# A change to a kernel

A Trainium2 kernel in Tile. Each change is traced through the code before it is run; then its result is given, and at the end why.

## The inputs

The reference program's inputs, by name, type and shape:

~~~text
L0_attn_hidden_states: float32 [2, 1024, 256]
L0_attn_Wqkv_w: float32 [4096, 256]
L0_attn_Wqkv_b: float32 [4096]
L0_attn_lambda_q1: float32 [128]
L0_attn_lambda_k1: float32 [128]
L0_attn_lambda_q2: float32 [128]
L0_attn_lambda_k2: float32 [128]
L0_attn_subln_w: float32 [256]
L0_attn_out_w: float32 [256, 2048]
L0_attn_out_b: float32 [256]
L0_ffn_W1: float32 [1024, 256]
L0_ffn_W2: float32 [256, 1024]
L0_ffn_W3: float32 [1024, 256]
L1_attn_Wq: float32 [256, 256]
L1_attn_bq: float32 [256]
L1_attn_Wk: float32 [256, 256]
L1_attn_bk: float32 [256]
L1_attn_Wv: float32 [256, 256]
L1_attn_bv: float32 [256]
L1_attn_Wo: float32 [256, 256]
L1_attn_bo: float32 [256]
L1_ffn_w12: float32 [8, 256, 256]
L1_ffn_w3: float32 [8, 256, 128]
L1_ffn_router_w: float32 [8, 256]
L1_ffn_expert_bias: float32 [8]
L1_ffn_sw1: float32 [1024, 256]
L1_ffn_sw2: float32 [1024, 256]
L1_ffn_sw3: float32 [256, 1024]
~~~

## The kernel

This version passes the check below. Parts that the changes do not touch are left out, as marked.

~~~python
import math
from collections import deque
from contextlib import ExitStack
from functools import partial
import concourse.bass as bass
import concourse.tile as tile
from concourse import mybir
from concourse.masks import make_identity
from concourse._compat import with_exitstack
F32 = mybir.dt.float32
F32R = mybir.dt.float32r
U32 = mybir.dt.uint32
BF16 = mybir.dt.bfloat16
AF = mybir.ActivationFunctionType
ALU = mybir.AluOpType
AX = mybir.AxisListType
PSUM = bass.MemoryType.PSUM
P = 128
B, S, D = 2, 1024, 256
NT = B * S
NCH = NT // P
NB = NT // 512
CB = S // P
EPS = 1e-5
NEG = -1.0e30
G = 4
HD = 128
LAMBDA_INIT = 0.8 - 0.6 * math.exp(-0.3 * 1)
QSCALE = HD ** -0.5
FF = 1024
NF = FF // P
NH, DH = 16, 16
NTL = 2
RD = 4 * DH
RS = 126
RM = RS + 2
HQ = 4
E = 8
NS = 2 * NT // P + E - 1
def spread(main, *others):
    n = len(main)
    done = [0] * len(others)
    for i, step in enumerate(main):
        step()
        for j, o in enumerate(others):
            want = (i + 1) * len(o) // n
            while done[j] < want:
                o[done[j]]()
                done[j] += 1
@with_exitstack
def block_kernel(ctx: ExitStack, tc: tile.TileContext, t: dict, out: bass.AP):
    nc = tc.nc
    const = ctx.enter_context(tc.tile_pool(name="const", bufs=1))
    xpool = ctx.enter_context(tc.tile_pool(name="xpool", bufs=1))
    xtp = ctx.enter_context(tc.tile_pool(name="xtp", bufs=4))
    small = ctx.enter_context(tc.tile_pool(name="small", bufs=4))
    wf = ctx.enter_context(tc.tile_pool(name="wf", bufs=1))
    psum = {}
    def banks(stack, name, wide, tags):
        pool = stack.enter_context(tc.tile_pool(name=name, bufs=1, space=PSUM))
        psum.update(pool=pool, wide=wide, bank=(8 - 2 * wide) // len(tags))
        psum.update(tags=tags, next=0)
    def ps_wide(name):
        return psum["pool"].tile([P, 2, 512], F32, tag="s", name=name, bufs=psum["wide"])
    def ps_bank(name, tag=None):
        if tag is None:
            tag = psum["tags"][psum["next"] % len(psum["tags"])]
            psum["next"] += 1
        return psum["pool"].tile([P, 512], F32, tag=tag, name=name, bufs=psum["bank"])
    xs = [xpool.tile([P, D], F32, tag=f"x{c}", name=f"x{c}") for c in range(NCH)]
    def load_x(chunks):
        for c in chunks:
            nc.sync.dma_start(out=xs[c], in_=t["x"][c * P : (c + 1) * P, :])
    load_x(range(4))
    ctx.enter_context(tc.manual_schedule(engines={mybir.EngineType.PE}))
    ident = const.tile([P, P], F32, tag="ident", name="ident")
    make_identity(nc, ident)
    mask_qk = const.tile([P, P], F32, tag="mask_qk", name="mask_qk")
# ... lines 79 to 83 left out
    mask_kq = const.tile([P, P], F32, tag="mask_kq", name="mask_kq")
# ... lines 85 to 89 left out
    neg_half = const.tile([P, 2], F32, tag="neg_half", name="neg_half")
    nc.gpsimd.memset(neg_half, -0.5)
    def load(pool, shape, src, name, tag=None, bufs=None):
        w = pool.tile(shape, F32, tag=tag or name, name=name, bufs=bufs)
        nc.sync.dma_start(out=w, in_=src)
        return w
    def rsqrt(dst, src, scale, n):
        nc.gpsimd.tensor_scalar(dst, src, scale, EPS, ALU.mult, ALU.add)
        nc.gpsimd.tensor_tensor(dst, dst, neg_half[:, :n], ALU.pow)
    def layernorm(xc, dst=None):
        st = small.tile([P, 6], F32, tag="ln_st", name="ln_st")
        nc.vector.bn_stats(st, xc)
        mv = small.tile([P, 2], F32, tag="ln_mv", name="ln_mv")
        nc.vector.bn_aggr(mv, st)
        rs = small.tile([P, 1], F32, tag="ln_rs", name="ln_rs")
        rsqrt(rs, mv[:, 1:2], 1.0, 1)
        nc.vector.tensor_scalar(
            xc if dst is None else dst, xc, mv[:, 0:1], rs, ALU.subtract, ALU.mult
        )
    def transposed(blk):
        xt = xtp.tile([P, 2, 512], F32, tag="xt", name=f"xt{blk}")
        pt = ps_wide("pxt")
        for kc in range(2):
# ... lines 113 to 121 left out
    def project(dst, w, cols, xt):
        for kc in range(2):
            nc.tensor.matmul(
                dst, lhsT=w[:, kc, cols], rhs=xt[:, kc, :], start=kc == 0, stop=kc == 1
            )
    l0 = ExitStack()
    banks(l0, "ps0", 2, ["po", "m"])
    wgp = l0.enter_context(tc.tile_pool(name="wgp", bufs=2))
    l0c = l0.enter_context(tc.tile_pool(name="l0c", bufs=1))
    qkv = l0.enter_context(tc.tile_pool(name="qkv", bufs=2))
    wk = l0.enter_context(tc.tile_pool(name="wk", bufs=2))
    def load_group(g, queue=nc.sync):
        wg = wgp.tile([P, 2, 1024], F32, tag="wg", name=f"wg{g}")
        queue.dma_start(out=wg, in_=t["wqkv"][g])
        return wg
# ... lines 137 to 148 left out
    bqs = l0c.tile([P, 16], F32, tag="bqs", name="bqs")
    nc.vector.tensor_scalar(bqs, bqk[:, :16], QSCALE, None, ALU.mult)
    lprod = l0c.tile([P, 2, HD], F32, tag="lprod", name="lprod")
    nc.vector.tensor_tensor(lprod, lam4[:, 0:2, :], lam4[:, 2:4, :], ALU.mult)
    lsum = l0c.tile([P, 2], F32, tag="lsum", name="lsum")
    nc.vector.tensor_reduce(lsum, lprod, AX.X, ALU.add)
    lexp = l0c.tile([P, 2], F32, tag="lexp", name="lexp")
    nc.scalar.activation(lexp, lsum, AF.Exp)
    neglam = l0c.tile([P, 1], F32, tag="neglam", name="neglam")
# ... lines 158 to 167 left out
    def hadamard_w2():
        raw = qkv.tile([P, NF, D], F32, tag="w", name="w2raw")
        nc.sync.dma_start(out=raw, in_=t["w2"].rearrange("(c p) n -> p c n", p=P))
        tmp = qkv.tile([P, NF, D], F32, tag="w", name="w2tmp")
        dst = wf.tile([P, NF, D], F32, tag="wc", name="w2h")
        def step(f2):
            pw = ps_bank("pw2", "m")
            for i in range(2):
                nc.tensor.matmul(
                    pw[:, i * D : (i + 1) * D], lhsT=had, rhs=raw[:, 2 * f2 + i, :],
                    start=True, stop=True,
                )
            nc.scalar.copy(
                tmp[:, 2 * f2 : 2 * f2 + 2, :].rearrange("p c n -> p (c n)"), pw
            )
            if f2 == NF // 2 - 1:
                butterflies()
        def butterflies():
            src, to = tmp, dst
            for h in (1, 2, 4):
                sv = src.rearrange("p (a two h) n -> p a two (h n)", two=2, h=h)
                tv = to.rearrange("p (a two h) n -> p a two (h n)", two=2, h=h)
                nc.gpsimd.tensor_tensor(tv[:, :, 0], sv[:, :, 0], sv[:, :, 1], ALU.add)
                nc.gpsimd.tensor_tensor(tv[:, :, 1], sv[:, :, 0], sv[:, :, 1], ALU.subtract)
                src, to = to, src
        return dst, [partial(step, f2) for f2 in range(NF // 2)]
    def l0_block(g, b):
        blk = dict(g=g, b=b, q=[[None, None], [None, None]], k=[None, None], v=[None, None])
        def q_step(n, hh, m):
            if m == 0:
                blk["q"][n][hh] = qkv.tile(
                    [P, 2, 512], F32, tag=f"q{n}", name=f"q{g}{b}{n}{hh}", bufs=(4, 2)[n]
                )
            i = 2 * hh + m
            pq = ps_bank("pq", "m")
            project(pq, wgs[g], bass.ts(i, P), xts[2 * b + n])
            nc.scalar.activation(
                blk["q"][n][hh][:, m, :], pq, AF.Identity,
                bias=bqs[:, 4 * g + i : 4 * g + i + 1], scale=QSCALE,
            )
        def k_step(n, m):
            if m == 0:
                blk["k"][n] = qkv.tile([P, 2, 512], F32, tag=f"k{n}", name=f"k{g}{b}{n}", bufs=2 - n)
            pk = ps_bank("pk", "m")
            project(pk, wgs[g], bass.ds(512 + m * P, P), xts[2 * b + n])
            j = 16 + 2 * g + m
            nc.vector.tensor_scalar(
                blk["k"][n][:, m, :], pk, bqk[:, j : j + 1], None, ALU.add
            )
        def v_step(n, half):
            if half == 0:
                blk["v"][n] = qkv.tile([P, 4, D], F32, tag=f"v{n}", name=f"v{g}{b}{n}", bufs=2 - n)
# ... lines 220 to 229 left out
            )
        def half(n):
            return [
                partial(q_step, n, 0, 0), partial(k_step, n, 0), partial(q_step, n, 0, 1),
                partial(k_step, n, 1), partial(v_step, n, 0), partial(q_step, n, 1, 0),
                partial(q_step, n, 1, 1), partial(v_step, n, 1),
            ]
        blk["steps"] = [half(0), half(1)]
        return blk
    def l0_step(blk, qi, hh, pair):
# ... lines 240 to 243 left out
        ssum = small.tile([P, 2], F32, tag="ssum", name="ssum")
        def scores(m):
            sc = ps_wide("sc")
            scf = sc.rearrange("p a n -> p (a n)")
            for k0 in range(0, w, 512):
                k1 = min(k0 + 512, w)
                nc.tensor.matmul(
                    scf[:, k0:k1], lhsT=blk["q"][n][hh][:, m, bass.ts(qi % 4, P)],
                    rhs=blk["k"][k0 // 512][:, m, : k1 - k0], start=True, stop=True,
                )
            nc.vector.tensor_tensor(
                scf[:, w - P : w], scf[:, w - P : w], mask_qk, ALU.add
            )
            nm = small.tile([P, 1], F32, tag="nm", name="nm")
            nc.vector.tensor_reduce(nm, scf[:, :w], AX.X, ALU.max, negate=True)
            e = wk.tile([P, S], F32, tag=f"e{m}", name=f"e{m}", bufs=3 - m)
            nc.scalar.activation(
                e[:, :w], scf[:, :w], AF.Exp, bias=nm, accum_out=ssum[:, m : m + 1]
            )
            hold["e"].append(e)
            if m == 1:
                es = hold["e"]
                rr = small.tile([P, 2], F32, tag="rr", name="rr")
                nc.vector.reciprocal(rr, ssum)
                cf = small.tile([P, 1], F32, tag="cf", name="cf")
                nc.vector.tensor_scalar(
                    cf, ssum[:, 0:1], neglam, rr[:, 1:2], ALU.mult, ALU.mult
                )
                nc.vector.tensor_copy(pair["r1"][:, hh : hh + 1], rr[:, 0:1])
                nc.vector.scalar_tensor_tensor(
                    es[0][:, :w], es[1][:, :w], cf, es[0][:, :w], ALU.mult, ALU.add
                )
        def turn(half):
# ... lines 277 to 280 left out
            if half == 0:
                hold["pT"] = wk.tile([P, S], F32, tag="pT", name="pT")
# ... lines 283 to 291 left out
        def values():
            if hh == 0:
                pair["po"] = ps_bank("po", "po")
            po = pair["po"]
            for kc in range(qi + 1):
                nc.tensor.matmul(
                    po[:, hh * D : (hh + 1) * D], lhsT=hold["pT"][:, bass.ts(kc, P)],
                    rhs=blk["v"][kc // 4][:, kc % 4, :], start=kc == 0, stop=kc == qi,
                )
            if hh == 1:
                norm()
        def norm():
            po, r1 = pair["po"], pair["r1"]
            ss = small.tile([P, 2], F32, tag="ss", name="ss")
            sq = wk.tile([P, D], F32, tag="sq", name="sq", bufs=1)
# ... lines 307 to 311 left out
            rs = small.tile([P, 2], F32, tag="rs", name="rs")
            rsqrt(rs, ss, 1.0 / D, 2)
            nc.gpsimd.tensor_tensor(rs, rs, r1, ALU.mult)
            on = pair["on"] = wk.tile([P, 4, P], F32, tag="on", name="on")
# ... lines 316 to 321 left out
    def l0_out(blk, qi, pair):
        g, c = blk["g"], blk["b"] * CB + qi
        def turn():
            pt = ps_bank("pot", "m")
            for i in range(4):
                nc.tensor.transpose(pt[:, bass.ts(i, P)], pair["on"][:, i, :], ident)
            oT = pair["oT"] = wk.tile([P, 4, P], F32, tag="oT", name="oT")
            nc.scalar.copy(oT.rearrange("p c n -> p (c n)"), pt)
        def product():
            py = ps_bank("py", "m")
            for i in range(4):
                nc.tensor.matmul(
                    py[:, :D], lhsT=pair["oT"][:, i, :], rhs=outw[:, 4 * g + i, :],
                    start=i == 0, stop=i == 3,
                )
            nc.vector.tensor_tensor(xs[c], xs[c], py[:, :D], ALU.add)
            if g == G - 1:
                layernorm(xs[c])
        return turn, product
    def gated(sgs, hT, wa, cols_a, wb, cols_b, xt):
        def step(f):
            pg = ps_wide("pg")
            project(pg[:, 0, :], wa, cols_a(f), xt)
            project(pg[:, 1, :], wb, cols_b(f), xt)
            sg = sgs()
            nc.scalar.activation(sg, pg[:, 0, :], AF.Sigmoid)
            nc.vector.tensor_tensor(sg, sg, pg[:, 0, :], ALU.mult)
            nc.vector.tensor_tensor(hT(f), sg, pg[:, 1, :], ALU.mult)
        return [partial(step, f) for f in range(NF)]
    def f0_down(blk, hT):
        def step(c):
            po = ps_bank("pd")
            for f in range(NF):
                nc.tensor.matmul(
                    po[:, :D], lhsT=hT(f)[:, bass.ts(c, P)], rhs=w2h[:, f, :],
                    start=f == 0, stop=f == NF - 1,
                )
            xc = xs[4 * blk + c]
            nc.vector.tensor_tensor(xc, xc, po[:, :D], ALU.add)
            layernorm(xc)
        return [partial(step, c) for c in range(4)]
    blocks = [l0_block(g, b) for g in range(G) for b in range(B)]
    def turn_x(blk):
        xts[blk] = transposed(blk)
        for c in range(4 * blk, 4 * blk + 4):
            nc.gpsimd.tensor_tensor(xs[c], xs[c], outb, ALU.add)
    turn_x(0)
    for step in blocks[0]["steps"][0]:
        step()
    turn_x(1)
    fill = deque()
    for i, blk in enumerate(blocks):
        fill.extend(blk["steps"][1])
        if i + 1 < len(blocks):
            fill.extend(blocks[i + 1]["steps"][0])
    flow = deque()
    outs = deque()
    def l0_round(scores, beside):
        none = lambda *a: None, lambda: None, None
        turn, values, ended = flow.popleft() if len(flow) == 2 or not scores else none
        product = None
        turn(0)
        if scores:
            scores(0)
        turn(1)
        if outs and outs[0] is None:
            outs.popleft()
            pair_turn, product = outs.popleft()
            pair_turn()
        elif outs:
            outs.appendleft(None)
        if beside:
            beside.popleft()()
        if scores:
            scores(1)
# ... lines 397 to 399 left out
        if ended:
            outs.append(ended)
    for i, blk in enumerate(blocks):
        g, b = blk["g"], blk["b"]
        if b == 0 and g + 1 < G:
            wgs.append(load_group(g + 1))
        if i == 0:
            w2h, hadamard = hadamard_w2()
        for qi in range(CB):
            if i == 0 and qi == 3:
                turn_x(2)
            if i == 0 and qi == 6:
                turn_x(3)
            pair = {"r1": small.tile([P, 2], F32, tag="r1", name="r1", bufs=6)}
            for hh in range(2):
                scores, turn, values = l0_step(blk, qi, hh, pair)
                if i == 1 and hadamard:
                    hadamard.pop(0)()
                l0_round(scores, fill)
                flow.append((turn, values, l0_out(blk, qi, pair) if hh else None))
    xt = transposed(0)
    h0 = [qkv.tile([P, NF // 2, 512], F32, tag="w", name=f"h0{i}") for i in range(2)]
    f0 = deque(
        gated(
            lambda: wk.tile([P, S], F32, tag="e1", name="sg")[:, :512],
            lambda f: h0[f // 4][:, f % 4, :], w1, lambda f: bass.ts(f, P),
            w3, lambda f: bass.ts(f, P), xt,
        )
    )
    while flow:
        l0_round(None, f0)
    flow.extend([(lambda half: None, lambda: None, None)] * 4)
    while outs:
        l0_round(None, f0)
    while f0:
        f0.popleft()()
    for step in f0_down(0, lambda f: h0[f // 4][:, f % 4, :]):
        step()
    l0.close()
    wl = ctx.enter_context(tc.tile_pool(name="wl", bufs=1))
# ... lines 440 to 451 left out
    big = ctx.enter_context(tc.tile_pool(name="big", bufs=1))
    def hidden(i):
        return big.tile([P, NF, 512], F32, tag=f"big{i % 3}", name="hidden")
    banks(ctx, "ps1", 3, ["po", "m"])
    rt = ctx.enter_context(tc.tile_pool(name="rt", bufs=1))
    chosen = rt.tile([P, 2, NCH, E], F32, tag="chosen", name="chosen")
    used = rt.tile([P, NCH, E], F32, tag="used", name="used")
    share = rt.tile([P, 2, NCH], F32, tag="share", name="share")
    slot = rt.tile([P, 2, NCH], U32, tag="slot", name="slot")
    wrow = rt.tile([P, NS], U32, tag="wrow", name="wrow")
    ones = rt.tile([P, P], F32, tag="ones", name="ones")
    nc.gpsimd.memset(ones, 1.0)
    earlier = rt.tile([P, P], F32, tag="earlier", name="earlier")
    nc.gpsimd.affine_select(
        out=earlier, in_=ones, compare_op=ALU.is_ge, fill=0.0, base=-1,
        pattern=[[1, P]], channel_multiplier=-1,
    )
    steps = rt.tile([P, NS], F32, tag="steps", name="steps")
    nc.gpsimd.iota(
        steps, pattern=[[P, NS]], base=0, channel_multiplier=0,
        allow_small_or_imprecise_dtypes=True,
    )
    lane = rt.tile([P, 1], F32, tag="lane", name="lane")
    nc.gpsimd.iota(
        lane, pattern=[[0, 1]], base=0, channel_multiplier=1,
        allow_small_or_imprecise_dtypes=True,
    )
    mid = ExitStack()
    l1c = mid.enter_context(tc.tile_pool(name="l1c", bufs=1))
    w1p = mid.enter_context(tc.tile_pool(name="w1p", bufs=2))
    identb = l1c.tile([P, P], BF16, tag="identb", name="identb")
    nc.vector.tensor_copy(identb, ident)
    maskb = l1c.tile([P, 2, P], BF16, tag="maskb", name="maskb")
    nc.vector.tensor_copy(maskb[:, 0, :], mask_qk)
    nc.vector.tensor_copy(maskb[:, 1, :], mask_kq)
    va = l1c.tile([P, CB, NH, 32], F32, tag="va", name="va")
    nc.gpsimd.memset(va, 0.0)
    nc.gpsimd.memset(va[:, :, :, DH : DH + 1], 1.0)
    al = l1c.tile([P, S], F32, tag="al", name="al")
    nc.gpsimd.iota(
        al, pattern=[[1, S]], base=-(S - 1), channel_multiplier=0,
        allow_small_or_imprecise_dtypes=True,
    )
    nc.gpsimd.tensor_scalar(al, al, slope, None, ALU.mult)
    alh = w1p.tile([P, S], F32R, tag="pe", name="alh", bufs=5)
    nc.scalar.activation(alh, al, AF.Identity, scale=sgn[:, 0:1])
    nc.gpsimd.tensor_scalar(al, al, sgn[:, 1:2], None, ALU.mult)
    nc.gpsimd.tensor_tensor(al.bitcast(F32R), al, alh.bitcast(F32), ALU.add)
    xg = tc.dram_tile([NS * P, D], F32, name="xg")
    yg = tc.dram_tile([NS * P, D], F32, name="yg")
    zero = l1c.tile([P, D], F32, tag="zero", name="zero")
    nc.gpsimd.memset(zero, 0.0)
    cleared = [
        nc.sync.dma_start(out=xg[j * P : (j + 1) * P, :], in_=zero) for j in range(NS)
    ]
    def temp(name):
        return w1p.tile([P, 2, 512], F32, tag="pe", name=name, bufs=5)
    def half_temp():
        return temp("sg")[:, 0, :]
    def f0_gated(blk, to):
        xt = transposed(blk)
        hT = hidden(blk - 1)
        to.append(lambda f: hT[:, f, :])
        return gated(
            half_temp, to[-1],
            w1, lambda f: bass.ts(f, P), w3, lambda f: bass.ts(f, P), xt,
        )
    def l1_begin(b, xt2):
        def turn(n):
            xt2.append(transposed(2 * b + n))
            for c in range(4 * n, 4 * n + 4):
                nc.gpsimd.tensor_tensor(xs[b * CB + c], xs[b * CB + c], bo1, ALU.add)
        return [partial(turn, n) for n in range(2)]
    NQ = NH // HQ
    def l1_values(xt2):
        def step(n):
            pv = ps_wide("pv1").rearrange("p a (b n) -> p (a b) n", b=2)
            for c in range(4):
                for kc in range(2):
                    nc.tensor.matmul(
                        pv[:, c, :], lhsT=xt2[n][:, kc, bass.ts(c, P)],
                        rhs=wv[:, kc, :], start=kc == 0, stop=kc == 1,
                    )
            for c in range(4):
                nc.vector.tensor_tensor(
                    va[:, 4 * n + c, :, :DH],
                    pv[:, c, :].rearrange("p (h e) -> p h e", e=DH),
                    bv1.rearrange("p (h e) -> p h e", e=DH),
                    ALU.add,
                )
        return [partial(step, n) for n in range(2)]
    def l1_project(tl, xt2, qk):
        def side(i, n):
            w, bias = ((wq, bq1), (wkk, bk1))[i]
            if n == 0:
                qk.append(w1p.tile([P, 2, S], F32R, tag=f"hl{i}", name=f"hl{i}", bufs=1))
            hi, lo = (qk[i][:, e, n * 512 : (n + 1) * 512] for e in range(2))
            pq = ps_bank("pq1", "m")
            project(pq, w, bass.ts(tl, P), xt2[n])
            nc.scalar.activation(hi, pq, AF.Identity, bias=bias[:, tl : tl + 1])
            nc.vector.scalar_tensor_tensor(
                lo, pq, bias[:, tl : tl + 1], hi.bitcast(F32), ALU.add, ALU.subtract
            )
        return [partial(side, i, n) for i in range(2) for n in range(2)]
    parts = [None] * 4
    def l1_parts(i):
        pool = big if i else l1c
        parts[i] = pool.tile([P, 2, 2, S], F32R, tag=f"big{i - 1}", name=f"qk{i}")
        for e in range(2):
            for r, v in ((RD, 1.0 - e), (RD + 32, 1.0 * e)):
                nc.gpsimd.memset(parts[i][r : r + 32, e, :, :].bitcast(F32), v)
    def l1_stack(u, qk):
        def head(h):
            n = HQ * (u % NQ) + h
            r = slice(DH * (n % 8), DH * (n % 8) + DH)
            j = h % 2
            to_ = parts[2 * (u % 2) + h // 2]
            q, k = (a.bitcast(F32) for a in qk)
            for i, to, rows, src in (
                (0, 0, 32, q[r, 0:1].to_broadcast([DH, 2, S])),
                (0, 32, 32, q[r, 1:2].to_broadcast([DH, 2, S])),
                (1, 0, 32, k[r]), (1, 32, 32, k[r]),
                (1, RD, 2, al[2 * n : 2 * n + 2]),
            ):
                nc.sync.dma_start(
                    out=to_[to : to + rows, i, j, :].bitcast(F32), in_=src
                )
        return [partial(head, h) for h in range(HQ)]
    def l1_maxima(u):
        mx = small.tile([P, CB, HQ], F32, tag="mx", name="mx", bufs=2)
        mp = small.tile([P, 2, HQ, 2, 4], F32, tag="mp", name="mp", bufs=2)
        def chunk(qi, k0, p, halves):
            w = (qi + 1) * P
            k1 = min(k0 + 512, w)
            sc = ps_wide("sm")
            st = parts[2 * (u % 2) + p]
            for j in range(2):
                nc.tensor.matmul(
                    sc[:, j, : k1 - k0], lhsT=st[:RS, 0, j, bass.ts(qi, P)],
                    rhs=st[:RS, 1, j, k0:k1], start=True, stop=k1 < w,
                )
                if k1 == w:
                    nc.tensor.matmul(
                        sc[:, j, k1 - k0 - P : k1 - k0], lhsT=identb, rhs=maskb[:, 0, :],
                        start=False, stop=True,
                    )
            to = mx[:, qi, 2 * p : 2 * p + 2]
            if w > 512:
                to = small.tile([P, 2], F32, tag=f"mx{k0}", name="mxp")
                halves.append(to)
            nc.vector.tensor_reduce(
                to.unsqueeze(2), sc[:, :, : k1 - k0], AX.X, ALU.max, negate=True
            )
            if len(halves) == 2:
                nc.vector.tensor_tensor(
                    mx[:, qi, 2 * p : 2 * p + 2], halves[0], halves[1], ALU.min
                )
        def split(half):
            m = mx[:, 4 * half : 4 * half + 4, :].rearrange("p i h -> p h i")
            hi, lo = mp[:, half, :, 0, :], mp[:, half, :, 1, :]
            nc.vector.tensor_copy(hi.bitcast(F32R), m)
            nc.vector.tensor_tensor(lo, m, hi, ALU.subtract)
        def turn(half):
            pm = ps_bank("pm", "m")
            nc.tensor.transpose(
                pm[:32, :P], mp[:, half].rearrange("p h e i -> p (h e i)"), ident
            )
            mT = w1p.tile([32, P], F32, tag="mT", name="mT")
            nc.scalar.copy(mT, pm[:32, :P])
            for h in range(HQ):
                nc.sync.dma_start(
                    out=parts[2 * (u % 2) + h // 2][
                        RS:RM, 0, h % 2, half * 512 : (half + 1) * 512
                    ].bitcast(F32),
                    in_=mT[8 * h : 8 * h + 8, :],
                )
        out = []
        for half in (1, 0):
            steps = []
            for qi in range(4 * half, 4 * half + 4):
                halves = [], []
                for k0 in reversed(range(0, (qi + 1) * P, 512)):
                    steps += [partial(chunk, qi, k0, p, halves[p]) for p in range(2)]
            out += [steps, partial(split, half), partial(turn, half)]
        return out
    def l1_attend(u):
        hold = {}
        def scores(qb, kc, p, pes):
            q0 = max(kc * P, qb * 512)
            w = (qb + 1) * 512 - q0
            sc = ps_wide("sk")
            st = parts[2 * (u % 2) + p]
            for j in range(2):
                nc.tensor.matmul(
                    sc[:, j, :w], lhsT=st[:RM, 1, j, bass.ts(kc, P)],
                    rhs=st[:RM, 0, j, q0 : q0 + w], start=True, stop=kc < 4 * qb,
                )
                if kc >= 4 * qb:
                    nc.tensor.matmul(
                        sc[:, j, :P], lhsT=identb, rhs=maskb[:, 1, :], start=False, stop=True
                    )
            pe = temp("pe")
            nc.scalar.activation(pe[:, :, :w], sc[:, :, :w], AF.Exp, scale=DH ** -0.5)
            pes.append((w, pe))
        def values(qb, kc, pes):
            if kc == 0:
                hold["po"] = ps_bank("po1", "po")
            for h in range(HQ):
                w, pe = pes[h // 2]
                nc.tensor.matmul(
                    hold["po"][32 * h : 32 * h + 32, 512 - w :],
                    lhsT=va[:, kc, HQ * (u % NQ) + h, :], rhs=pe[:, h % 2, :w],
                    start=kc == 0, stop=kc == 4 * qb + 3,
                )
            if kc == 4 * qb + 3:
                if qb == 1:
                    hold["oT"] = w1p.tile([P, 2, 512], F32, tag="oT1", name="oT1", bufs=1)
                nc.scalar.copy(hold["oT"][:, qb, :], hold["po"])
                extra.append(partial(out, qb))
        def out(qb):
            pt = ps_bank("pt1", "m")
            for i in range(4):
                nc.tensor.transpose(
                    pt[:, bass.ts(i, P)], hold["oT"][:, qb, bass.ts(i, P)], ident
                )
            pv = pt.rearrange("p (a e) -> p a e", e=32)
            rd = small.tile([P, 16, 1], F32, tag="rd", name="rd")
            nc.vector.reciprocal(rd, pv[:, :, DH : DH + 1])
            c0 = HQ * (u % NQ) * DH
            for i in range(4):
                nc.vector.tensor_tensor(
                    osb[:, 4 * qb + i, c0 : c0 + 64].rearrange("p (j e) -> p j e", e=DH),
                    pv[:, 4 * i : 4 * i + 4, :DH],
                    rd[:, 4 * i : 4 * i + 4, :].to_broadcast([P, 4, DH]),
                    ALU.mult,
                )
        groups = []
        for qb in (1, 0):
            for kc in range(4 * qb + 4):
                pes = []
                groups.append(
                    (partial(scores, qb, kc, 0, pes), partial(scores, qb, kc, 1, pes),
                     partial(values, qb, kc, pes))
                )
        return groups
    def l1_out(b):
        hold = {}
        def turn(n):
            pt = ps_wide("pto").rearrange("p a n -> p (a n)")
            for i in range(4):
                for kc in range(2):
                    nc.tensor.transpose(
                        pt[:, (2 * i + kc) * P : (2 * i + kc + 1) * P],
                        osb[:, 4 * n + i, bass.ts(kc, P)], ident,
                    )
            to = temp("aT").rearrange("p a n -> p (a n)")
            hold["aT"] = to.rearrange("p (i c n) -> p i c n", i=4, c=2)
            nc.scalar.copy(to[:, :512], pt[:, :512])
            nc.vector.tensor_copy(to[:, 512:], pt[:, 512:])
        def product(n):
            py = ps_wide("py1").rearrange("p a (b n) -> p (a b) n", b=2)
            for i in range(4):
                for kc in range(2):
                    nc.tensor.matmul(
                        py[:, i, :], lhsT=hold["aT"][:, i, kc, :], rhs=wo[:, kc, :],
                        start=kc == 0, stop=kc == 1,
                    )
            for i in range(4):
                xc = xs[b * CB + 4 * n + i]
                nc.vector.tensor_tensor(xc, xc, py[:, i, :], ALU.add)
                layernorm(xc)
        return [partial(f, n) for n in (1, 0) for f in (turn, product)]
    NU = B * NQ
    xt2 = [[], []]
    qk = [[] for _ in range(NU // 2)]
    hs = [None]
    for blk in range(1, NB):
        main = f0_gated(blk, hs)
        beside = []
        if blk > 1:
            beside.append(f0_down(blk - 1, hs[blk - 1]))
        if blk > 1:
            l1_parts(blk - 2)
        if blk == 3:
            beside.append(
                l1_begin(0, xt2[0]) + l1_project(0, xt2[0], qk[0])
                + l1_stack(0, qk[0])
            )
        spread(main, *beside)
    sw1 = load(wf, [P, 2, FF], t["sw1"].rearrange("(k p) f -> p k f", p=P), "sw1", tag="wa")
    sw2 = load(wf, [P, 2, FF], t["sw2"].rearrange("(k p) f -> p k f", p=P), "sw2", tag="wb")
    l1_parts(2)
    sm1, split1, turn1, sm0, split0, turn0 = l1_maxima(0)
    spread(
        f0_down(NB - 1, hs[NB - 1]), l1_values(xt2[0]),
        sm1 + [split1] + sm0[:2] + [turn1] + sm0[2:] + [split0],
    )
    l1_parts(3)
    osb = wf.tile([P, CB, D], F32, tag="wc", name="osb")
    extra = deque([turn0])
    late = None
    rank = const.tile([P, 4, E], F32, tag="rank", name="rank")
    nc.gpsimd.iota(
        rank, pattern=[[0, 4], [-1, E]], base=E, channel_multiplier=0,
        allow_small_or_imprecise_dtypes=True,
    )
    def route(blk, xt):
        def tl(name, n=E):
            return small.tile([P, 4, n], F32, tag="rt_" + name, name="rt_" + name, bufs=2)
        def wide(a):
            return a.to_broadcast([P, 4, E])
        pr = ps_bank("pr", "m")
        prv = pr[:, : 4 * E].rearrange("p (c e) -> p c e", e=E)
# ... lines 765 to 773 left out
        nc.vector.tensor_tensor(
            sel, sc, be.unsqueeze(1).to_broadcast([P, 4, E]), ALU.add
        )
        picked = []
        for i in range(2):
            mx = tl(f"mx{i}", 1)
            nc.vector.tensor_reduce(mx, sel, AX.X, ALU.max)
            cand = tl(f"cand{i}")
            nc.vector.tensor_tensor(cand, sel, wide(mx), ALU.is_equal)
            nc.vector.tensor_tensor(cand, cand, rank, ALU.mult)
            first = tl(f"first{i}", 1)
# ... lines 785 to 787 left out
            nc.vector.tensor_copy(chosen[:, i, 4 * blk : 4 * blk + 4, :], oh)
            picked.append(oh)
            if i == 0:
                nc.vector.scalar_tensor_tensor(
# ... lines 792 to 808 left out
    def prefix(wp, name, src, n, inner):
        cur = wp.tile([P, n, inner], F32, tag=name + "0", name=name, bufs=1)
        nc.vector.memset(cur[:, 0, :], 0.0)
        nc.vector.tensor_copy(cur[:, 1:, :], src[:, : n - 1, :])
        k = 1
        while k < n:
            nxt = wp.tile([P, n, inner], F32, tag=f"{name}{k}", name=name, bufs=1)
            nc.vector.tensor_copy(nxt[:, :k, :], cur[:, :k, :])
            nc.vector.tensor_tensor(nxt[:, k:, :], cur[:, k:, :], cur[:, : n - k, :], ALU.add)
            cur, k = nxt, 2 * k
        return cur
    def places_of_tokens(wp):
        before = prefix(wp, "cum", used, NCH, E)
        mine = wp.tile([P, E, 1], F32, tag="mine", name="mine", bufs=1)
        nc.vector.tensor_reduce(mine, used.rearrange("p c e -> p e c"), AX.X, ALU.add)
        pp = ps_bank("pp", "m")
        flat = lambda a: a.rearrange("p c e -> p (c e)")
        nc.tensor.matmul(pp[:, :P], lhsT=earlier, rhs=flat(used), start=True, stop=False)
        nc.tensor.matmul(pp[:, :P], lhsT=ones, rhs=flat(before), start=False, stop=True)
        nc.tensor.matmul(pp[:, P : P + E], lhsT=ones, rhs=flat(mine), start=True, stop=True)
        more = wp.tile([P, E, NCH], F32, tag="more", name="more", bufs=1)
        nc.vector.tensor_tensor(
            more, pp[:, P : P + E].unsqueeze(2).to_broadcast([P, E, NCH]),
            steps[:, :NCH].unsqueeze(1).to_broadcast([P, E, NCH]), ALU.is_gt,
        )
        tiles = wp.tile([P, E, 1], F32, tag="tiles", name="tiles", bufs=1)
        nc.vector.tensor_reduce(tiles, more, AX.X, ALU.add)
        first = prefix(wp, "first", tiles, E, 1)
        end = wp.tile([P, E, 1], F32, tag="end", name="end", bufs=1)
# ... lines 838 to 840 left out
        place = wp.tile([P, NCH, E], F32, tag="place", name="place", bufs=1)
        nc.vector.tensor_tensor(
            place, pp[:, :P].rearrange("p (c e) -> p c e", e=E),
            flat(first).unsqueeze(1).to_broadcast([P, NCH, E]), ALU.add,
        )
        for i in range(2):
            at = wp.tile([P, NCH, E], F32, tag=f"at{i}", name=f"at{i}", bufs=1)
            nc.vector.tensor_tensor(at, chosen[:, i], place, ALU.mult)
            sum_ = wp.tile([P, NCH, 1], F32, tag=f"sum{i}", name=f"sum{i}", bufs=1)
            nc.vector.tensor_reduce(sum_, at, AX.X, ALU.add)
            nc.vector.tensor_copy(slot[:, i, :], sum_.rearrange("p c o -> p (c o)"))
        past = wp.tile([P, NS, E], F32, tag="past", name="past", bufs=1)
        nc.vector.tensor_tensor(
            past, flat(end).unsqueeze(1).to_broadcast([P, NS, E]),
            steps.unsqueeze(2).to_broadcast([P, NS, E]), ALU.is_le,
        )
        who = wp.tile([P, NS, 1], F32, tag="who", name="who", bufs=1)
        nc.vector.tensor_reduce(who, past, AX.X, ALU.add)
        nc.vector.tensor_scalar(who, who, float(E - 1), float(P), ALU.min, ALU.mult)
        nc.vector.tensor_scalar(who, who, lane, None, ALU.add)
        nc.vector.tensor_copy(wrow, who.rearrange("p c o -> p (c o)"))
    f1 = [{} for _ in range(NB)]
    def f1_turn(blk):
        f1[blk]["xt"] = transposed(blk)
    def f1_route(blk):
        route(blk, f1[blk]["xt"])
    def f1_shared(sgs, blk):
        hS = hidden(blk)
        f1[blk]["s"] = hS
        return gated(
            sgs, lambda f: hS[:, f, :], sw1, lambda f: bass.ts(f, P), sw2,
            lambda f: bass.ts(f, P), f1[blk]["xt"],
        )
    for u in range(NU):
        b, up = divmod(u, NQ)
        groups = l1_attend(u)
        places = [[] for _ in groups]
        behind = [[] for _ in groups]
        maxima = deque()
        if u + 1 < NU:
            heads = l1_stack(u + 1, qk[(u + 1) // 2])
            places[0] += heads[:2]
            places[1] += heads[2:]
            sm1, split1, turn1, sm0, split0, turn0 = l1_maxima(u + 1)
            maxima.extend(sm1 + sm0)
            behind[9] += [split1, partial(extra.appendleft, turn1)]
            behind[11] += [split0, partial(extra.appendleft, turn0)]
        else:
            shared = f1_shared(half_temp, 0)
            for i in range(6):
                places[2 * (i // 2) + 1].append(shared[i])
        if u == NU - 2:
            for blk in range(2):
                places[2 * blk].append(partial(f1_turn, blk))
                places[2 * blk + 1].append(partial(f1_route, blk))
        if u % 2 == 0 and u + 2 < NU:
            t2 = (u + 2) // 2
            b2 = t2 // NTL
            if not xt2[b2]:
                begin = l1_begin(b2, xt2[b2])
                places[0] += begin[:1]
                places[1] += begin[1:]
            for i, step in enumerate(l1_project(t2 % NTL, xt2[b2], qk[t2])):
                behind[3 + i].append(step)
        if up == 0 and b:
            behind[0] += l1_values(xt2[b])
            behind[2].append(lambda b=b: extra.extend(l1_out(b - 1)))
        for i, (sa, sb, av) in enumerate(groups):
            some = deque(maxima.popleft() for _ in range(3 * (i > 3 and bool(maxima))))
            sa()
            if some:
                some.popleft()()
            sb()
            if late is not None:
                late()
            if some:
                some.popleft()()
            for step in places[i]:
                step()
            if extra:
                extra.popleft()()
            if some:
                some.popleft()()
            late = av
            for step in behind[i]:
                step()
    late()
    shared[6]()
    extra.popleft()()
    shared[7]()
    while extra:
        extra.popleft()()
    turn1, product1, turn0, product0 = l1_out(B - 1)
    turn1()
    shared = f1_shared(half_temp, 1)
    for i, then in enumerate(
        (
            [product1], [turn0], [product0], [], [partial(f1_turn, 3)],
            [partial(f1_route, 3), partial(f1_turn, 2)], [partial(f1_route, 2)], [],
        )
    ):
        shared[i]()
        for step in then:
            step()
        if i == 1:
            sw3 = load(
# ... lines 947 to 949 left out
    wp = ctx.enter_context(tc.tile_pool(name="f1p", bufs=3))
    acc = [wp.tile([P, D], F32, tag=f"acc{c}", name=f"acc{c}", bufs=1) for c in range(NCH)]
    def f1_down(c):
        hS = f1[c // 4]["s"]
        po = ps_bank("pd1")
        for f in range(NF):
            nc.tensor.matmul(
                po[:, :D], lhsT=hS[:, f, bass.ts(c % 4, P)], rhs=sw3[:, f, :],
                start=f == 0, stop=f == NF - 1,
            )
        nc.vector.tensor_tensor(acc[c], xs[c], po[:, :D], ALU.add)
    def wait_for(inst, others):
        for o in others:
            tc.add_manual_dep(
                inst.ins, o.ins.name,
                mybir.DependencyInfo(mybir.DependencyClass.Sync, mybir.DependencyReason.DATA),
                reason="rows of the tiles",
            )
    sent = []
    def send():
        for c in range(NCH):
            for i in range(2):
                d = nc.gpsimd.indirect_dma_start(
                    out=xg[:, :],
                    out_offset=bass.IndirectOffsetOnAxis(ap=slot[:, i, c : c + 1], axis=0),
                    in_=xs[c], in_offset=None,
                )
                for o in sent:
                    tc.declare_no_dep(d.ins, o.ins, reason="other rows")
                wait_for(d, cleared)
                sent.append(d)
    def f1_expert(j):
        hold = {}
        def fetch():
            hold["w"] = wp.tile([P, 3 * D], F32, tag="we", name="we", bufs=6)
            nc.gpsimd.indirect_dma_start(
                out=hold["w"], out_offset=None, in_=t["we"],
                in_offset=bass.IndirectOffsetOnAxis(ap=wrow[:, j : j + 1], axis=0),
            )
            hold["x"] = wp.tile([P, D], F32, tag="xj", name="xj", bufs=6)
            d = nc.sync.dma_start(out=hold["x"], in_=xg[j * P : (j + 1) * P, :])
            wait_for(d, sent)
        def turn():
            pt = ps_wide("pxj")[:, 0, :]
            for kc in range(2):
                nc.tensor.transpose(pt[:, bass.ts(kc, P)], hold["x"][:, bass.ts(kc, P)], ident)
            hold["xT"] = wp.tile([P, D], F32, tag="xjT", name="xjT")
            nc.scalar.copy(hold["xT"], pt[:, :D])
        def hidden():
            ph = ps_wide("ph")
            for kc in range(2):
                nc.tensor.matmul(
                    ph[:, 0, :D], lhsT=hold["xT"][:, bass.ts(kc, P)],
                    rhs=hold["w"][:, kc * D : (kc + 1) * D], start=kc == 0, stop=kc == 1,
                )
            h = wp.tile([P, P], F32, tag="hj", name="hj")
            nc.scalar.activation(h, ph[:, 0, :P], AF.Sigmoid)
            nc.vector.tensor_tensor(h, h, ph[:, 0, :P], ALU.mult)
            nc.vector.tensor_tensor(h, h, ph[:, 0, P:D], ALU.mult)
            hold["h"] = h
        def turn_hidden():
            pt = ps_bank("phj", "m")
            nc.tensor.transpose(pt[:, :P], hold["h"], ident)
            hold["hT"] = wp.tile([P, P], F32, tag="hjT", name="hjT")
            nc.vector.tensor_copy(hold["hT"], pt[:, :P])
        def product():
            py = ps_bank("pyj", "po")
            nc.tensor.matmul(
                py[:, :D], lhsT=hold["hT"], rhs=hold["w"][:, 2 * D :], start=True, stop=True
            )
            y = wp.tile([P, D], F32, tag="yj", name="yj")
            nc.scalar.copy(y, py[:, :D])
            nc.sync.dma_start(out=yg[j * P : (j + 1) * P, :], in_=y)
        return fetch, turn, hidden, turn_hidden, product
    ys = [[] for _ in range(NCH)]
    def f1_gather(c):
        for i in range(2):
            g = wp.tile([P, D], F32, tag="yt", name="yt", bufs=12)
            nc.gpsimd.indirect_dma_start(
                out=g, out_offset=None, in_=yg[:, :],
                in_offset=bass.IndirectOffsetOnAxis(ap=slot[:, i, c : c + 1], axis=0),
            )
            ys[c].append(g)
    eps = const.tile([P, 1], F32, tag="eps", name="eps")
    nc.gpsimd.memset(eps, EPS)
    def f1_join(c):
        hold = {}
        def first():
            for i in range(2):
                nc.vector.scalar_tensor_tensor(
                    acc[c], ys[c][i], share[:, i, c : c + 1], acc[c], ALU.mult, ALU.add
                )
            st = small.tile([P, 6], F32, tag="ln_st", name="ln_st")
            nc.vector.bn_stats(st, acc[c])
            mv = hold["mv"] = small.tile([P, 2], F32, tag="ln_mv", name="ln_mv")
            nc.vector.bn_aggr(mv, st)
            rs = hold["rs"] = small.tile([P, 1], F32, tag="ln_rs", name="ln_rs")
            nc.scalar.activation(rs, mv[:, 1:2], AF.Sqrt, bias=eps)
        def second():
            mv, rs = hold["mv"], hold["rs"]
            nc.vector.reciprocal(rs, rs)
            y = wp.tile([P, D], F32, tag="y", name="y")
            nc.vector.tensor_scalar(y, acc[c], mv[:, 0:1], rs, ALU.subtract, ALU.mult)
            nc.sync.dma_start(out=out[c * P : (c + 1) * P, :], in_=y)
        return first, second
    f1_down(0)
# ... lines 1056 to 1062 left out
    sgs = lambda: wp.tile([P, 512], F32, tag="sg", name="sg")
    for step in f1_shared(sgs, 2):
        step()
    shared = f1_shared(sgs, 3)
    for step in shared[:4]:
        step()
    def tile_step(j):
        if j + 4 < NS:
            experts[j + 4][0]()
        for k in range(4):
            if 0 <= j - k < NS:
                experts[j - k][k + 1]()
    spread([partial(tile_step, j) for j in range(NS + 3)], shared[4:])
    order = [4, 5, 6, 7, 0, 8, 9, 10, 1, 11, 12, 13, 2, 14, 15, 3]
    AHEAD = 5
# ... lines 1078 to 1081 left out
    with tc.manual_schedule(engines=engines):
        for c in order[:AHEAD]:
            f1_gather(c)
        for i in range(NCH + 2):
            if i < NCH and order[i] >= 4:
                f1_down(order[i])
            if 1 <= i < NCH + 1:
# ... lines 1089 to 1093 left out
def _arrays(i):
# ... lines 1095 to 1097 left out
    w = a["L0_attn_Wqkv_w"]
    groups = []
    for g in range(G):
        rows = np.concatenate(
            [
                w[g * 512 : (g + 1) * 512],
# ... lines 1104 to 1106 left out
        )
        groups.append(rows.T.reshape(2, P, 1024).transpose(1, 0, 2))
    bias = a["L0_attn_Wqkv_b"]
    had = np.ones((1, 1), f)
# ... lines 1111 to 1115 left out
    slope = np.zeros((P, 1), f)
    slope[: 2 * NH, 0] = np.repeat(slopes, 2) * f(DH**0.5)
    low = np.arange(P) % 2 == 1
    sgn = np.stack([np.where(low, -1.0, 1.0), low], axis=1).astype(f)
# ... lines 1120 to 1127 left out
    d = {
        "x": a["L0_attn_hidden_states"].reshape(NT, D),
        "wqkv": np.stack(groups),
        "bqk": bias[:3072].reshape(24, P).T,
        "bv": bias[3072:],
        "lam": np.stack(
            [a["L0_attn_lambda_" + n] for n in ("q1", "q2", "k1", "k2")]
        ),
        "outw": a["L0_attn_out_w"].T,
# ... lines 1137 to 1160 left out
def kernel(**inputs):
# ... lines 1162 to 1166 left out
    for name, a in _arrays(inputs).items():
        arrays[f"in_{name}_dram"] = a
        args[name] = nc.dram_tensor(
            f"in_{name}_dram", a.shape, mybir.dt.from_np(a.dtype), kind="ExternalInput"
        ).ap()
    out = nc.dram_tensor("out_dram", (NT, D), F32, kind="ExternalOutput").ap()
# ... lines 1173 to 1177 left out
~~~

## The check

Each version is built for the chip and then run in the instruction-level simulator with its race detector on. The run must end, and the outputs must be finite and agree with the reference within bounds. A version can fail by a data race, a semaphore race, a deadlock, NaN or inf, wrong values, a read of memory that it has not written, or a refusal by the build. The simulator fills memory that was never written with NaN and refuses most reads of bytes that still belong to an earlier tile. Tile gives a tile its slot at its first write; tiles of one tag take their slots in the order in which the code first writes them, while other ready work may be reordered; a deadlock over slots is found when the kernel is built. The race detector takes semaphore waits and drains, with what follows from them, as order. Queue order serves between TensorE's matmuls and transposes, except in the row-tile case below; on another engine it does not order a compute instruction's write after an earlier compute instruction's read, whatever the distance. It also counts as data races, when nothing orders them, two engines on one PSUM bank and 32-partition quadrant, reads included; two matmuls from different row tiles of one tiling mode into one bank and quadrant; and two Pool instructions in which different Q7 cores both read or both write the same 16 partitions, the cores being counted from each operand's start partition. A wait on an engine's compute instruction covers its earlier compute instructions. Most reads of SBUF or PSUM bytes last written under another tensor's name are refused, padding included.

## Change 1, to the kernel above

~~~diff
--- before.py
+++ after.py
@@ -560,23 +560,29 @@
         for e in range(2):
             for r, v in ((RD, 1.0 - e), (RD + 32, 1.0 * e)):
                 nc.gpsimd.memset(parts[i][r : r + 32, e, :, :].bitcast(F32), v)
-    def l1_stack(u, qk):
-        def head(h):
-            n = HQ * (u % NQ) + h
-            r = slice(DH * (n % 8), DH * (n % 8) + DH)
-            j = h % 2
-            to_ = parts[2 * (u % 2) + h // 2]
+    def l1_stack(u, qk, half):
+        c = slice(512 * half, 512 * half + 512)
+        def pair(p):
             q, k = (a.bitcast(F32) for a in qk)
-            for i, to, rows, src in (
-                (0, 0, 32, q[r, 0:1].to_broadcast([DH, 2, S])),
-                (0, 32, 32, q[r, 1:2].to_broadcast([DH, 2, S])),
-                (1, 0, 32, k[r]), (1, 32, 32, k[r]),
-                (1, RD, 2, al[2 * n : 2 * n + 2]),
-            ):
+            to_ = parts[2 * (u % 2) + p].bitcast(F32)
+            rows = []
+            for j in range(2):
+                n = HQ * (u % NQ) + 2 * p + j
+                rows.append(slice(DH * (n % 8), DH * (n % 8) + DH))
+                nc.sync.dma_start(out=to_[:32, 1, j, c], in_=k[rows[j], :, c])
                 nc.sync.dma_start(
-                    out=to_[to : to + rows, i, j, :].bitcast(F32), in_=src
-                )
-        return [partial(head, h) for h in range(HQ)]
+                    out=to_[RD : RD + 2, 1, j, c], in_=al[2 * n : 2 * n + 2, c]
+                )
+            nc.gpsimd.tensor_copy(
+                to_[32:64, 1, :, c].bitcast(F32R), to_[:32, 1, :, c].bitcast(F32R)
+            )
+            for j in range(2):
+                for i in range(2):
+                    nc.sync.dma_start(
+                        out=to_[32 * i : 32 * i + 32, 0, j, c],
+                        in_=q[rows[j], i : i + 1, c].to_broadcast([DH, 2, 512]),
+                    )
+        return [partial(pair, p) for p in range(2)]
     def l1_maxima(u):
         mx = small.tile([P, CB, HQ], F32, tag="mx", name="mx", bufs=2)
         mp = small.tile([P, 2, HQ, 2, 4], F32, tag="mp", name="mp", bufs=2)
@@ -590,14 +596,15 @@
                     sc[:, j, : k1 - k0], lhsT=st[:RS, 0, j, bass.ts(qi, P)],
                     rhs=st[:RS, 1, j, k0:k1], start=True, stop=k1 < w,
                 )
-                if k1 == w:
+            if k1 == w:
+                for j in range(2):
                     nc.tensor.matmul(
                         sc[:, j, k1 - k0 - P : k1 - k0], lhsT=identb, rhs=maskb[:, 0, :],
                         start=False, stop=True,
                     )
             to = mx[:, qi, 2 * p : 2 * p + 2]
             if w > 512:
-                to = small.tile([P, 2], F32, tag=f"mx{k0}", name="mxp")
+                to = small.tile([P, 2], F32, tag=f"mx{k0}", name="mxp", bufs=10)
                 halves.append(to)
             nc.vector.tensor_reduce(
                 to.unsqueeze(2), sc[:, :, : k1 - k0], AX.X, ALU.max, negate=True
@@ -625,15 +632,15 @@
                     ].bitcast(F32),
                     in_=mT[8 * h : 8 * h + 8, :],
                 )
-        out = []
-        for half in (1, 0):
-            steps = []
-            for qi in range(4 * half, 4 * half + 4):
-                halves = [], []
-                for k0 in reversed(range(0, (qi + 1) * P, 512)):
-                    steps += [partial(chunk, qi, k0, p, halves[p]) for p in range(2)]
-            out += [steps, partial(split, half), partial(turn, half)]
-        return out
+        two = {(qi, p): [] for qi in range(CB) for p in range(2)}
+        pieces = [
+            [
+                [partial(chunk, qi, k0, p, two[qi, p]) for qi in range(q0, q0 + 4)]
+                for p in range(2)
+            ]
+            for q0, k0 in ((4, 512), (4, 0), (0, 0))
+        ]
+        return pieces, split, turn
     def l1_attend(u):
         hold = {}
         def scores(qb, kc, p, pes):
@@ -646,7 +653,8 @@
                     sc[:, j, :w], lhsT=st[:RM, 1, j, bass.ts(kc, P)],
                     rhs=st[:RM, 0, j, q0 : q0 + w], start=True, stop=kc < 4 * qb,
                 )
-                if kc >= 4 * qb:
+            if kc >= 4 * qb:
+                for j in range(2):
                     nc.tensor.matmul(
                         sc[:, j, :P], lhsT=identb, rhs=maskb[:, 1, :], start=False, stop=True
                     )
@@ -735,20 +743,22 @@
         if blk == 3:
             beside.append(
                 l1_begin(0, xt2[0]) + l1_project(0, xt2[0], qk[0])
-                + l1_stack(0, qk[0])
+                + [f for pair in zip(*(l1_stack(0, qk[0], n) for n in (1, 0))) for f in pair]
             )
         spread(main, *beside)
     sw1 = load(wf, [P, 2, FF], t["sw1"].rearrange("(k p) f -> p k f", p=P), "sw1", tag="wa")
     sw2 = load(wf, [P, 2, FF], t["sw2"].rearrange("(k p) f -> p k f", p=P), "sw2", tag="wb")
     l1_parts(2)
-    sm1, split1, turn1, sm0, split0, turn0 = l1_maxima(0)
+    pieces, split, turn = l1_maxima(0)
+    (a0, a1), (b0, b1), (c0, c1) = pieces
     spread(
         f0_down(NB - 1, hs[NB - 1]), l1_values(xt2[0]),
-        sm1 + [split1] + sm0[:2] + [turn1] + sm0[2:] + [split0],
+        a0 + b0 + c0 + a1 + b1 + [partial(split, 1)] + c1[:2] + [partial(turn, 1)]
+        + c1[2:] + [partial(split, 0)],
     )
     l1_parts(3)
     osb = wf.tile([P, CB, D], F32, tag="wc", name="osb")
-    extra = deque([turn0])
+    extra = deque([partial(turn, 0)])
     late = None
     rank = const.tile([P, 4, E], F32, tag="rank", name="rank")
     nc.gpsimd.iota(
@@ -878,13 +888,26 @@
         behind = [[] for _ in groups]
         maxima = deque()
         if u + 1 < NU:
-            heads = l1_stack(u + 1, qk[(u + 1) // 2])
-            places[0] += heads[:2]
-            places[1] += heads[2:]
-            sm1, split1, turn1, sm0, split0, turn0 = l1_maxima(u + 1)
-            maxima.extend(sm1 + sm0)
-            behind[9] += [split1, partial(extra.appendleft, turn1)]
-            behind[11] += [split0, partial(extra.appendleft, turn0)]
+            pieces, split, turn = l1_maxima(u + 1)
+            if u == 0:
+                pieces = [pieces[i][p] for p in range(2) for i in range(2)] + pieces[2]
+                counts = [0] * 4 + [3] * 8
+            else:
+                pieces = [two for pair in pieces for two in pair]
+            for some in pieces:
+                maxima.extend(some)
+            later = l1_stack(u + 1, qk[(u + 1) // 2], 1)
+            for step, pair in enumerate(l1_stack(u + 1, qk[(u + 1) // 2], 0)):
+                places[step] += [later[step]] * (u == 0) + [pair]
+            for step, half in ((9 if u == 0 else 7, 1), (11, 0)):
+                behind[step] += [
+                    partial(split, half), partial(extra.appendleft, partial(turn, half))
+                ]
+            if u + 2 < NU:
+                for step in range(2):
+                    places[8 + step].append(
+                        lambda u=u, p=step: l1_stack(u + 2, qk[(u + 2) // 2], 1)[p]()
+                    )
         else:
             shared = f1_shared(half_temp, 0)
             for i in range(6):
@@ -901,12 +924,12 @@
                 places[0] += begin[:1]
                 places[1] += begin[1:]
             for i, step in enumerate(l1_project(t2 % NTL, xt2[b2], qk[t2])):
-                behind[3 + i].append(step)
+                behind[3 + i + (u == 0)].append(step)
         if up == 0 and b:
             behind[0] += l1_values(xt2[b])
             behind[2].append(lambda b=b: extra.extend(l1_out(b - 1)))
         for i, (sa, sb, av) in enumerate(groups):
-            some = deque(maxima.popleft() for _ in range(3 * (i > 3 and bool(maxima))))
+            some = deque(maxima.popleft() for _ in range(min(counts[i], len(maxima))))
             sa()
             if some:
                 some.popleft()()
~~~

### Trace

1. The hunks, in the diff's order.
   - `l1_stack` takes `half` and copies 512 columns per call. It works in pairs of heads, with DMAs into `parts` rows 0–31 and `RD`, a Pool `tensor_copy` from rows 0–31 to 32–63, and broadcast DMAs for q.
   - The mask matmuls in `chunk` move to a second loop over `j`, and `mxp` gets `bufs=10`.
   - `l1_maxima` now returns `pieces, split, turn`, with `two` holding the halves.
   - The mask matmuls in `scores` move likewise.
   - The blk 3 `beside` list calls the stack for halves 1 and 0, and the first maxima get a new order.
   - The `u` loop reorders `pieces`, adds `counts`, moves the split steps, and adds an early `l1_stack(u + 2, ..., 1)` at `places[8]` and `places[9]`.
   - The projections move one step at u=0, and the number of maxima per group comes from `counts`.

2. Shapes in `l1_stack`. `k[rows[j], :, c]` is [16, 2, 512] into a [32, 512] destination: 16384 elements on both sides, in the order of the old [16, 2, 1024] into [32, 1024]. `q[rows[j], i : i + 1, c].to_broadcast([DH, 2, 512])` fills rows 32i to 32i+31, which are the old targets 0 and 32. The `al` slice is [2, 512] on both sides. Rows 32–63 on the k side used to receive `k[r]` a second time; they now come from the copy of rows 0–31, the same bytes. All old rows are still written.

3. Is the Pool copy legal? It reads SBUF rows 0–31 and writes SBUF rows 32–63, all SBUF, which Pool can reach. Counted from each operand's start, cores 0 and 1 do both. The printed Pool writers of `parts` are the memsets at rows 64–95 and 96–127, so they never touch bytes of rows 32–63. Every copy uses the same two cores, so a later copy into these bytes does not switch cores. The source rows come from DMAs, which Tile orders by semaphore. No race is seen here.

4. Does the early stack overwrite data still in use? At u, `places[8]` and `places[9]` write columns 512–1023 of `parts[2 * (u % 2) + p]`. Groups 0–7 of `l1_attend(u)` are qb=1 and groups 8–11 are qb=0. In the latter kc is 0 to 3 and q0 to q0+w lies in 0–512, so both operands stay in columns 0–511. Columns 512–1023 were last read by the scores of groups 0–7, already emitted, and Tile orders the DMAs after those reads.

5. Is `qk[(u + 2) // 2]` ready, and is it kept long enough? At u=0 the projections run at `behind[4]` to `behind[7]`, before `places[8]`. At u=2 they run at `behind[3]` to `behind[6]`. For odd u the projection belongs to the round before. Tag `hl{i}` has one buffer: at u=0 the last readers of `qk[0]` are `places[0]` and `places[1]`, before `behind[4]`. At u=2 the last readers of `qk[1]` are the half-0 pairs of head group 3, again at places 0 and 1. No slot cycle arises.

6. The mask loops: for each `j` the group opens with `start=True` on `sc[:, j]`, one bank of a two-bank tile, and its second matmul comes after the other bank's first. Clearing `has_written` stays within one bank, as the Trainium skill's PSUM page says of the zero region, so neither `j` disturbs the other.

7. Slots of `mxp`. With order a0, a1, b0, b1 there are 8 tiles of tag `mx512` live when the b pieces begin, against 10 buffers. Tag `mx0` is taken in b0 and b1 and consumed in the same chunk. For the first call the order a0, b0, c0, a1, b1 has at most 4 live. `two[qi, p]` collects exactly two entries for qi of 4 and up, and none below.

8. The first maxima. `split(1)` comes after a0, b0, c0, a1 and b1, so all 16 chunks of qi 4–7 precede it. `split(0)` follows `c1[2:]`. Both halves of `mx` are complete.

9. The u=0 trip. `pieces` is a0, b0, a1, b1, c0, c1, four chunks each, 24 in all. `counts = [0] * 4 + [3] * 8`. Groups 4 to 9 take 18 chunks, so the 16 of half 1 are done before `behind[9]` runs `split(1)`. Groups 10 and 11 bring the total to 24 before `split(0)`.

10. The u=1 trip. The else branch is only `pieces = [two for pair in pieces for two in pair]`, giving a0, a1, b0, b1, c0, c1. What is `counts` here? No printed line other than the one under `if u == 0` assigns it, so it keeps `[0] * 4 + [3] * 8`. No name error results, and 24 chunks are still drained by group 11.

11. Where does the split fall at u=1? `for step, half in ((9 if u == 0 else 7, 1), (11, 0))` puts `split(1)` in `behind[7]`. Groups 4, 5, 6 and 7 have emitted 3 chunks each, so 12 chunks: a0, a1 and b0. The four chunks of b1, which are p=1, k0=0, qi 4–7, start in group 8. Two chunks a group from group 0 would give 16 by group 7, but the retained list gives 12.

12. What does the early split read? `m = mx[:, 4 * half : 4 * half + 4, :]` with half=1 reads `mx[:, 4:8, 0:4]`. For w > 512, `mx[:, qi, 2 * p : 2 * p + 2]` is written only by the `ALU.min` step once `len(halves) == 2`, which for p=1 happens in b1. So `mx[:, 4:8, 2:4]` has no writer before `nc.vector.tensor_copy(hi.bitcast(F32R), m)` in program order. Tile takes dependences from program order, so the later b1 writes are held behind this read rather than ahead of it.

13. Which bytes lie there? Tag `mx` has `bufs=2`; the calls for u+1 = 0, 1, 2 make three tiles, so the tile for head group 2 takes the slot of the first. Its a and b0 chunks claim that slot by their first write of columns 0:2. Columns 2:4 of qi 4–7 still carry the first tile's bytes, and the simulator refuses such a read. The last `u` has an empty `maxima`, which is harmless.

14. Weighing. The stack copy, the early half-1 stack and the PSUM reordering all hold on the printed lines. The split at u=1 lacks four of its producing chunks on every schedule, because the omission is in emission order. The forecast is a refused read of another tile's bytes in `split(1)` at u=1, met before any wrong maximum could reach the outputs.

Verdict before the run: it reads memory that it has not written, or goes out of bounds (chance of passing: 3 in 100).

### Result

The version read memory that it had not written, or went out of bounds.

~~~text
RuntimeError: Attempt to read data for sbuf tensor mx_8695 (id: 1766) accessed memory that's potentially conflicting with
  - mx_7962 (line 587, id: 1684)
~~~

## Trying a fix

Steps 10 to 13 found this: `mx_8695` is the `mx` tile whose unwritten columns `split(1)` reads at u=1, and `mx_7962` (line 587) the slot's earlier tile. The `else` branch must supply its own `counts`, draining 16 chunks by group 7 and 24 by group 11.

~~~diff
--- before.py
+++ after.py
@@ -895,4 +895,5 @@
             else:
                 pieces = [two for pair in pieces for two in pair]
+                counts = [2] * 12
             for some in pieces:
                 maxima.extend(some)
~~~

Two chunks a group put a0 and a1 in groups 0 to 3, b0 and b1 in 4 to 7, c0 and c1 in 8 to 11, so both splits follow all their producers. The a chunks read only columns 512–1023, stacked one trip earlier; b and c follow the half-0 stack at places 0 and 1. The same line serves every later trip. At most 8 `mx512` tiles wait against 10 buffers. What remains is a second fault hidden until now, perhaps in the early stack or the Pool copy. Chance of passing: 85 in 100.

The patched version passed the check.

The run confirms that the refused read is gone at every trip and that no second fault that the check finds hid behind it; the patched version was not run on a chip. The patch cures the fault by emitting the missing producers earlier, and gives up no part of the change. "must supply its own `counts`" is too strong: with the inherited list, `split(1)` at `behind[9]` would follow 18 chunks, but would undo its earlier place.

## Why change 1 failed

Tile takes its dependences from the order in which the code emits instructions, so it cannot hold a read for a write emitted after it. By the check's rule, most reads of bytes that still belong to an earlier tile are refused, and the `tensor_copy` in `split(1)` is such a read. Before the change, the split at `behind[9]` protected these lines: groups 4 to 9 had emitted 18 chunks, and half 1 needs 16.

On a chip the split would take another head group's maxima. They serve as a softmax shift, which the division by the `va` ones column would cancel unless the exponentials overflow or vanish; nothing printed bounds that (not run).

The trace in hindsight. Steps 10 to 12 decided it: the retained list, 12 chunks by group 7, and b1 as the only writer of columns 2:4. Recounted, 4 × 3 = 12 and 8 × 2 = 16 hold.

One step is false in a detail. Step 13 says "Its a and b0 chunks claim that slot". For w > 512 an a chunk writes only its `mxp` tile; the slot is first written by the `ALU.min` in b0. The conclusion stands.

The pass of the patched version, which keeps the Pool copy, the early half-1 stack and the mask reordering, closes those doubts for the simulator, though it tested none of these alone.

To carry over. When a producer list is reordered or its consumer moved earlier, work out for each trip which pieces the emission schedule has released by then, including trips where the schedule variable is merely inherited from an earlier trip.
